# A change to a kernel

A Trainium2 kernel in raw Bass. Each change is traced through the code before it is run; then its result is given, and at the end why.

## The inputs

From the reference program:

~~~python
kernel_name = 'mk_gnn_preln_d2_gnn_r16_4a58ac'
~~~

The reference program's inputs, by name, type and shape:

~~~text
x: float32 [5000, 64]
src: int32 [165000]
dst: int32 [165000]
edge_attr_64: float32 [165000, 64]
edge_weight: float32 [165000]
L0_gnn_encW: float32 [64, 64]
L0_gnn_encb: float32 [64]
L0_gnn_eencW: float32 [64, 64]
L0_gnn_eencb: float32 [64]
L0_gnn_convW1: float32 [4, 64, 128]
L0_gnn_convb1: float32 [4, 128]
L0_gnn_convLnG: float32 [4, 128]
L0_gnn_convLnB: float32 [4, 128]
L0_gnn_convW2: float32 [4, 128, 64]
L0_gnn_convb2: float32 [4, 64]
L0_gnn_t: float32 [4]
L0_gnn_normG: float32 [4, 64]
L0_gnn_normB: float32 [4, 64]
L0_gnn_linW: float32 [64, 64]
L0_gnn_linb: float32 [64]
~~~

## The kernel

This version passes the check below. Parts that the changes do not touch are left out, as marked.

~~~python
from contextlib import ExitStack
import concourse.bass as bass
from concourse import mybir
F32 = mybir.dt.float32
BF16 = mybir.dt.bfloat16
I32 = mybir.dt.int32
ALU = mybir.AluOpType
ACT = mybir.ActivationFunctionType
AX_X = mybir.AxisListType.X
P = 128
N, D, E, L = 5000, 64, 165000, 4
D2 = 2 * D
NT = N // 125
NPAD = P * NT
K = 12
W = P * K
NW = 54
HALF = NW * W
LAST = 4
LW = NW - LAST // 2 + LAST
FULLW = LW - LAST
EPAD = 2 * HALF
GT = 4
NG = K // GT
# ... lines 25 to 35 left out
NC_CHUNK = 5
CT = NT // NC_CHUNK
MC = 10
MT = NT // MC
# ... lines 40 to 43 left out
ROWS = EPAD // W
ROWS_REAL = E // W
assert B_PARTS * K == B_REAL and NPAD == 5120 and CPART * CTILE == FLAT and ZCOLS * P * NW * L == EPAD * D
class Chain:
    def __init__(self, eng, sem, base=0):
        self.eng, self.sem, self.base, self.n = eng, sem, base, 0
    def __call__(self, ins):
        self.n += 1
        ins.then_inc(self.sem, 1)
        self.eng.wait_ge(self.sem, self.base + self.n)
def gnn(nc, x, src, dst, edge_attr, edge_weight, encW, encb, eencW, eencb, W1, b1, lnG, lnB, W2, b2,
# ... lines 55 to 58 left out
    src_tile, wgt_tile, lo_tile, hi_tile = (dram(f"{n}_tile", [EPAD]) for n in ("src", "wgt", "lo", "hi"))
# ... lines 60 to 62 left out
    h_tab = dram("h_tab", [NPAD, D])
# ... lines 64 to 67 left out
    with ExitStack() as whole:
        def sb(name, shape, dt=F32, ctx=whole):
            return ctx.enter_context(nc.sbuf_tensor(name, shape, dt))[tuple([slice(None)] * len(shape))]
        def sem(name):
            return whole.enter_context(nc.semaphore(name))
# ... lines 73 to 76 left out
        last_idx = sb("last_idx", [P, NT], I32)
        first_idx = sb("first_idx", [P, NT], I32)
        win_hot = sb("win_hot", [P, LW])
        patch_i = sb("patch_i", [P, 3], I32)
        cpen = sb("cpen", [1, 1])
        x_acc = sb("x_acc", [P, NT, D])
        xin = sb("xin", [P, NT, D])
        h_cur = sb("h_cur", [P, NT, D])
        W1s = sb("W1s", [D + 1, L, D2])
        W2s = sb("W2s", [D2, L, D])
        lnGs = sb("lnGs", [D2, L])
        lnBs = sb("lnBs", [D2, L])
        ln_eps = sb("ln_eps", [P, 1])
        b2s = sb("b2s", [P, L, D])
        nGs = sb("nGs", [P, L, D])
        nBs = sb("nBs", [P, L, D])
        ts = sb("ts", [P, L])
# ... lines 94 to 99 stand in the diff
        turn = whole.enter_context(nc.psum_tensor("turn", [P, 1024], F32))[:, :]
        ps = [bank[:, i * 512:(i + 1) * 512] for bank, count in ((zl, 3), (rx, 3), (turn, 2)) for i in range(count)]
        with ExitStack() as c:
            dflat_i = sb("dflat_i", [P, FLAT], I32, c)
# ... lines 104 to 108 left out
            row_i = sb("node_row_i", [P, P + 1], I32, c)
            row_t_i = sb("node_col_i", [P, NT], I32, c)
# ... lines 111 to 125 left out
            before = sb("before", [P, NT], F32, c)
# ... lines 127 to 143 left out
            cleared, pool_made, id_made = sem("cleared"), sem("pool_made"), sem("id_made")
            in_dst, in_par, in_x, in_enc, in_bfirst, in_cpen = (
                sem(f"in_{n}") for n in ("dst", "par", "x", "enc", "bfirst", "cpen"))
            out_tabs, out_dst, out_pen, out_h = (
                sem(f"out_{n}") for n in ("tabs", "dst", "pen", "h"))
            dst_f, pen_f, bcnt_ok, bcnt_ps, tiles_ok, cnt_ok = (
                sem(f"has_{n}") for n in ("dstf", "penf", "bcnt", "bcntps", "tiles", "cnt"))
            hots_ok, tiles_ps, end1_ok, prev_ps, before_ps = (
                sem(f"has_{n}") for n in ("hots", "tilesps", "end1", "prevps", "beforeps"))
            xnT_ps, xnT_sb, enc_ps, enc_sb = (
                sem(f"has_{n}") for n in ("xnTps", "xnTsb", "encps", "encsb"))
            g_cleared, norm_v, norm_a, norm_g = (sem(n) for n in ("g_cleared", "norm_v", "norm_a", "norm_g"))
            RG = 5
            in_rows = [sem(f"in_rows{i}") for i in range(RG)]
            set_step = sem("set_step")
            N_CLEAR = 7
            with nc.Block() as block:
# ... lines 161 to 171 stand in the diff
                    sp.wait_ge(pen_f, 1)
                    sp.dma_start(run_pen[0:EPAD].rearrange("(p i) -> p i", i=FLAT), pen[:, :]).then_inc(out_pen, 16)
                    sp.dma_start(run_pen[EPAD:EPAD + 16].unsqueeze(0), pen_end[:, :]).then_inc(out_pen, 16)
                    sp.wait_ge(out_pen, 32)
                    sp.dma_start(cpen_b[:, :], run_pen[HALF:HALF + 1].unsqueeze(0)).then_inc(in_cpen, 16)
                    for k in range(NC_CHUNK):
                        sp.wait_ge(enc_sb, k + 1)
                        sp.dma_start(h_tab.rearrange("(p t) d -> p t d", t=NT)[:, k * CT:(k + 1) * CT, :],
                                     h_cur[:, k * CT:(k + 1) * CT, :]).then_inc(out_h, 16)
                    sp.wait_ge(cleared, N_CLEAR)
                    sp.wait_ge(g_cleared, 1)
                    sp.dma_start(sums[ZROW:ZROW + P, 0:D], ones[:, 0:D]).then_inc(out_tabs, 16)
# ... lines 184 to 189 stand in the diff
                    g.dma_start(b_first_i[:, :], dst[HALF:HALF + 1].partition_broadcast(P)).then_inc(in_bfirst, 16)
                    g.iota(row_i[:, :], [[NT, P + 1]], 0, 0).then_inc(pool_made, 1)
                    g.iota(row_t_i[:, :], [[1, NT]], -NT, 0).then_inc(pool_made, 1)
                    g.iota(node_i[:, :], [[1, NT]], 0, NT).then_inc(pool_made, 1)
                    g.iota(win_i[:, 0:FULLW], [[W, FULLW]], HALF, 0).then_inc(pool_made, 1)
                    g.iota(win_i[:, FULLW:LW + 1], [[W // 2, LAST + 1]], HALF + FULLW * W, 0).then_inc(pool_made, 1)
# ... lines 196 to 208 left out
                                    ALU.mult).then_inc(norm_g, 1)
                    g.wait_ge(tiles_ok, 1)
                    g.wait_ge(out_dst, 32)
# ... lines 212 to 217 stand in the diff
                    for p0, p1 in ((0, 112), (112, N // NT)):
                        a.dma_start(h_cur[p0:p1, :, :].rearrange("p t d -> p (t d)"),
# ... lines 220 to 224 left out
                    a.dma_start(attrW[D:D2, D:D2], eencW).then_inc(in_par, 16)
                    with nc.allow_non_contiguous_dma("columns of parameters, once"):
                        a.dma_start(attrB[0:D, :], eencb.unsqueeze(1)).then_inc(in_par, 16)
                        a.dma_start(attrB[D:D2, :], eencb.unsqueeze(1)).then_inc(in_par, 16)
# ... lines 229 to 235 left out
                    for dest, v in ((nGs, normG), (nBs, normB)):
                        a.dma_start(dest[:, 0:L - 1, :].rearrange("p l d -> p (l d)"),
                                    v[1:L, :].rearrange("l d -> (l d)").partition_broadcast(P)).then_inc(in_par, 16)
                        a.dma_start(dest[:, L - 1, :], v[0, :].partition_broadcast(P)).then_inc(in_par, 16)
# ... lines 240 to 254 left out
                def _(pe):
# ... lines 256 to 295 left out
                def _(v):
# ... lines 297 to 360 left out
                    v.wait_ge(enc_sb, NC_CHUNK)
# ... lines 362 to 370 left out
                    link(v.tensor_tensor(win_hot[:, :], win_le[:, 0:LW], win_le[:, 1:LW + 1], ALU.subtract))
# ... lines 372 to 387 left out
                    link(v.tensor_copy(first_idx[:, :], before[:, :]))
                    link(v.scalar_tensor_tensor(out=cnt_t[:, :], in0=cnt_r[:, :], scalar=-1.0 - ZROW, in1=has[:, :],
# ... lines 390 to 404 stand in the diff
            u = [sb(f"u{i}", [P, W], F32, c) for i in range(2)]
            segmax = sb("segmax", [P, W], F32, c)
# ... lines 407 to 409 left out
            st_all = sb("st_all", [P, 2, 2, K, D2], F32, c)
# ... lines 411 to 413 left out
            wmax = sb("wmax", [P, LW], F32, c)
            wjunk = sb("wjunk", [P, LW], F32, c)
            wmean = sb("wmean", [P, 3, L], F32, c)
            tcur = sb("tcur", [P, 2], F32, c)
            ncur = sb("ncur", [P, 2, D], F32, c)
            lncur = sb("lncur", [D2, 2], F32, c)
            W1c = sb("W1c", [D + 1, D2], F32, c)
            W2c = sb("W2c", [D2, D], F32, c)
            prow = sb("prow", [1, 4, D2], F32, c)
# ... lines 423 to 426 left out
            ptmp = sb("ptmp", [1, 2, D], F32, c)
            pagg = sb("pagg", [1, 2, D], F32, c)
# ... lines 429 to 453 stand in the diff
                sem(n) for n in ("z_ps", "u_ok", "l_ok", "diff_ok", "ex_ok", "max_ok", "sums_ok", "back_ps", "back_sb"))
            dve_step, node_step, centre_step, den_ok, tcur_ok, gather_go = (
                sem(n) for n in ("dve_step", "node_step", "centre_step", "den_ok", "tcur_ok", "gather_go"))
            carry_ok, prow_ps, pold_in, pdiff_ok, pexp_ok, pnew_ok, patched = (
                sem(n) for n in ("carry_ok", "prow_ps", "pold_in", "pdiff_ok", "pexp_ok", "pnew_ok", "patched"))
            hin_ok, hinT_ps, hinT_sb, y_ps, ysum_ok, yroot_ok, y_ok, yT_ps, zT_sb, o_ps = (
                sem(n) for n in ("hin_ok", "hinT_ps", "hinT_sb", "y_ps", "ysum_ok", "yroot_ok", "y_ok", "yT_ps", "zT_sb",
                                 "o_ps"))
            x_ok, xsum_ok, xroot_ok, ha_ok, h_ok, tab_out = (
                sem(n) for n in ("x_ok", "xsum_ok", "xroot_ok", "ha_ok", "h_ok", "tab_out"))
            at_ps, at_sb, heads_zero, load_go = sem("at_ps"), sem("at_sb"), sem("heads_zero"), sem("load_go")
            BU, AU = NG, 2
            idx_last_in, feat_out = sem("idx_last_in"), [sem(f"feat_out{i}") for i in range(2)]
            FT0 = 16
            LAST_LISTS = sum(E - h * HALF - FULLW * W - s * W // 2 > 0 for s in range(LAST) for h in range(2))
            Z0, U0, L0, M0, S0, BP0, BS0, A0, D0 = DEPTH, NG, 2, 2, 2, 2 * BU, BU + 1, 2, 1
            PAIRS = LW // 2
            FULL_PAIRS = FULLW // 2
            XG_LAYER = 32 * GT * FULLW // DEPTH + 32 * GT // 2 * LAST // DEPTH
            dn_in = [xg_in[n // NG][n % NG] for n in range(MC)]
# ... lines 474 to 483 left out
            with nc.Block() as block:
                @block.sync
                def _(sp):
# ... lines 487 to 494 left out
                    def load_penalties(g, w, b):
                        sp.wait_ge(max_ok, g + 1)
                        sp.wait_ge(l_ok, g + 1)
                        sp.sem_inc(load_go, 1)
# ... lines 499 to 510 left out
                    def load_small(g, s, b, first):
                        sp.wait_ge(z_ps, g + 1 - 2 + Z0)
                        at_ = FULLW * W + s * W // 2
                        if first:
                            for h in range(2):
                                kept = min(max(E - h * HALF - at_, 0), W // 2)
                                n, begin = (kept // (K // 2), h * HALF + at_) if kept else (P, 0)
                                piece = slice(begin, begin + n * K // 2)
                                sp.dma_start(ea[b][0:n, h, 0:K // 2, :], edge_attr[piece, :].rearrange("(p k) f -> p k f", k=K // 2)
                                             ).then_inc(ea_in[b], 16)
                        else:
                            sp.dma_start(turned[b][:, :, 0:GC // 2], feat_v[FULLW + s, :, :, 0:GC // 2]).then_inc(ea_in[b], 16)
                        sp.wait_ge(max_ok, g + 1)
                        sp.wait_ge(l_ok, g + 1)
                        sp.sem_inc(load_go, 1)
                        for h in range(2):
# ... lines 527 to 537 stand in the diff
                            for h in range(2):
                                n = min(max(E - h * HALF - at_, 0), W // 2) // (K // 2)
                                if n:
                                    sp.dma_start(idx_last[0:n, s, h, :], src[h * HALF + at_:h * HALF + at_ + n * K // 2]
                                                 .rearrange("(p k) -> p k", k=K // 2)).then_inc(idx_last_in, 16)
                    halves = sums[0:EPAD, :].rearrange("(h x) c -> h x c", h=2)
                    def store_small(g, s, b):
                        sp.wait_ge(back_sb, BU * (g + 1) + BS0)
                        begin = FULLW * W + s * W // 2
                        sp.dma_start(halves[:, begin:begin + W // 2, :].rearrange("h (p k) c -> p h (k c)", k=K // 2),
                                     st[b][:, :, 0:K // 2, :].rearrange("p h k c -> p h (k c)")).then_inc(st_out[b], 16)
# ... lines 549 to 552 left out
                    head_pieces = run_head[0:EPAD, :].rearrange("(g p i) d -> g p (i d)", g=L * NW, p=P)
                    def clear(g):
                        sp.dma_start(head_pieces[g], zeros[:, :]).then_inc(heads_zero, 16)
                    def store_nodes(k):
# ... lines 557 to 578 stand in the diff
                                load(l * LW + 2 * i + 2 + b, 2 * i + 2 + b, b, first)
                                if first:
                                    keep_features(2 * i + b, b)
                                store(l * LW + 2 * i + b, 2 * i + b, b)
                                clear(l * NW + 2 * i + b)
                        for b in range(2):
                            load_small(l * LW + FULLW + b, b, b, first)
                            if first:
                                keep_features(FULLW - 2 + b, b)
                            store(l * LW + FULLW - 2 + b, FULLW - 2 + b, b)
                            clear(l * NW + FULLW - 2 + b)
                        for b in range(2):
                            load_small(l * LW + FULLW + 2 + b, 2 + b, b, first)
                            if first:
                                keep_features(FULLW + b, b, GT // 2)
                            store_small(l * LW + FULLW + b, b, b)
                            clear(l * NW + FULLW + b)
                        for b in range(2):
                            if first:
                                keep_features(FULLW + 2 + b, b, GT // 2)
                            store_small(l * LW + FULLW + 2 + b, 2 + b, b)
                        for b in range(2):
                            sp.wait_ge(st_out[b], 16 * PAIRS * (l + 1) + 32)
                        sp.dma_start(pold.rearrange("p a d -> p (a d)"), sums[bass.ds(last, 1), :]).then_inc(pold_in, 16)
                        sp.dma_start(hrow[:, :], h_tab[bass.ds(split, 1), :]).then_inc(pold_in, 16)
                        sp.wait_ge(pnew_ok, l + 1)
                        sp.dma_start(h_tab[bass.ds(split, 1), :], hnew[:, :]).then_inc(patched, 16)
                        sp.wait_ge(patched, 32 * l + 16)
                        sp.dma_start(h_cur[:, bass.ds(split_t, 1), :], h_tab.rearrange("(p t) d -> p t d", t=NT)
                                     [:, bass.ds(split_t, 1), :]).then_inc(patched, 16)
                        for b in range(2):
                            sp.wait_ge(feat_out[b], 16 * PAIRS + FT0)
                            load((l + 1) * LW + b, b, b, False)
                        for k in range(MC):
                            sp.wait_ge(h_ok, MC * l + k + 1)
                            store_nodes(k)
                    layer(0, True)
                    with sp.Fori(1, L) as l:
                        layer(l, False)
                    sp.wait_ge(tab_out, 16 * MC * L + 16)
                    sp.wait_ge(out_lists, 16 * 5)
                    sp.wait_ge(out_tabs, 16 * (2 + ACCS))
                    sp.wait_ge(heads_zero, 16 * L * NW)
                    for b in range(2):
                        sp.wait_ge(ea_in[b], 32 * PAIRS + 16 * (PAIRS * (L - 1) + 1))
                        sp.wait_ge(rp_in[b], rp_count(L, 0, GT))
                @block.gpsimd
                def _(g_):
                    def window(g, w, l, b, gt=GT, small=None):
                        if small is None:
                            g_.wait_ge(idx_ok, l * FULLW + w + 1)
                            g_.sem_inc(gather_go, 1)
                        for k in range(NG * gt):
                            if k == 0:
                                g_.wait_ge(z_ps, g + 1 - DEPTH + Z0)
                                g_.sem_inc(gather_go, 1)
                            for h in range(2):
# ... lines 636 to 648 stand in the diff
                            g_.wait_ge(st_out[b], 16 * PAIRS * (l + 1) + 32)
                            g_.sem_inc(gather_go, 1)
# ... lines 651 to 656 stand in the diff
                    pe.sem_inc(back_ps, BP0)
                    def forward(g, i, l, b, turn_, place, gt=GT):
                        pe.wait_ge(ea_in[b], ea_count(l, i))
                        first = isinstance(l, int)
                        for gr in range(NG if first else 0):
                            if gr == 0:
                                pe.wait_ge(at_sb, AU * g + A0)
                                pe.wait_ge(back_sb, BU * (g - 1) + BS0)
                            if gr == NG - 1:
                                pe.wait_ge(at_sb, AU * g + 1 + A0)
                            for j in range(gt):
                                for h in range(2):
                                    ins = pe.matmul(ps[6 + gr % 2][h * D:(h + 1) * D, j * P:(j + 1) * P],
                                                    ea[b][:, h, gr * gt + j, :], ident[:, :], start=True, stop=True)
                            if gr:
                                ins.then_inc(at_ps, 1)
                        pe.wait_ge(diff_ok, g + D0)
                        for gr in range(NG):
                            if first:
                                pe.wait_ge(at_sb, AU * g + max(gr, 1) + A0)
                            pe.matmul(ps[gr][:, 0:gt * P], attrW[:, :], (at if first else turned)[b][:, gr, 0:gt * P],
                                      start=True, stop=True)
                            pe.wait_ge(xg_in[place][gr], xg_count(l, turn_, gt, NG * place + gr))
# ... lines 680 to 684 left out
                    def back(g, b, gt=GT):
                        for r in range(2 * BU):
                            gr, s_ = r % NG, r // NG
# ... lines 688 to 699 left out
                    def layer(l):
# ... lines 701 to 714 left out
                        pe.wait_ge(back_sb, BU * (g0 + LW) + BS0)
# ... lines 716 to 719 left out
                        pe.wait_ge(u_ok, NG * (g0 + LW) + U0)
                        pe.wait_ge(patched, 32 * (l + 1))
                        base = MC * l
                        for k in range(MC + 1):
# ... lines 724 to 735 left out
                            if k < MC:
# ... lines 737 to 741 left out
                            if k:
# ... lines 743 to 745 left out
                                for j in range(MT):
                                    ins = pe.matmul(ps[2][:, j * D:(j + 1) * D], zT[:, j * P:(j + 1) * P], W2c[:, :],
                                                    start=True, stop=True)
                                ins.then_inc(o_ps, 1)
                    layer(0)
                    with pe.Fori(1, L) as l:
# ... lines 752 to 758 stand in the diff
                            a.dma_start(dest[r0:r1, :], lst[r0 * W:r1 * W].rearrange("(r i) -> r i", i=W)).then_inc(in_lists, 16)
                        a.dma_start(dest[ROWS_REAL:ROWS, 0:E - whole_rows], lst[whole_rows:E].unsqueeze(0)).then_inc(in_lists, 16)
                    a.sem_inc(u_ok, U0)
                    for b in range(2):
                        a.sem_inc(feat_out[b], FT0)
                    a.sem_inc(at_sb, A0)
                    a.sem_inc(l_ok, L0)
                    a.sem_inc(back_sb, BS0)
                    for b in range(2):
                        a.sem_inc(st_out[b], 32)
                    def logits(g, i, l, b, gt=GT):
                        width = NG * gt * P
                        banks = turn.rearrange("p (g c) -> p g c", g=2)
                        for n, (gr, count) in enumerate(((0, 2), (2, 1)) if isinstance(l, int) else ()):
# ... lines 773 to 776 left out
                            a.activation(at[b][:, gr:gr + count, 0:gt * P], banks[:, 0:count, 0:gt * P], ACT.Copy).then_inc(at_sb, 1)
# ... lines 778 to 788 left out
                    def empty(g, i, l, b, gt=GT):
                        a.wait_ge(st_out[b], 16 * (l * PAIRS + i) + 32)
                        for r in range(2 * BU):
                            gr, s_ = r % NG, r // NG
# ... lines 793 to 803 left out
                    def layer(l):
# ... lines 805 to 862 left out
                def _(v):
                    lists = idx_full.rearrange("p w h k -> p (w h k)")
                    v.wait_ge(idx_full_in, 32)
                    for b in range(DEPTH):
                        v.tensor_copy(idx[b].rearrange("p h k -> p (h k)"), lists[:, b * 2 * K:(b + 1) * 2 * K]).then_inc(idx_ok, 1)
                    v.sem_inc(max_ok, M0)
                    v.sem_inc(ha_ok, 1)
                    v.sem_inc(sums_ok, S0)
                    v.sem_inc(diff_ok, D0)
                    STEPS = 6
                    def next_lists(w, b):
                        v.tensor_copy(idx[b].rearrange("p h k -> p (h k)"), lists[:, bass.ds(w * 2 * K, 2 * K)]).then_inc(idx_ok, 1)
                    def window(g, w, i, l, b, place, width=W):
                        link = Chain(v, dve_step, g * STEPS)
                        v.wait_ge(l_ok, g + 1 + L0)
                        if width == W:
                            next_lists(w + DEPTH, place)
                        link(v.tensor_tensor_scan(rx[:, 0:width], rp[b][:, 0:width], zl[:, 0:width], carry[:, 0:1], ALU.min, ALU.max))
                        v.tensor_tensor_scan(segmax[:, 0:width][:, ::-1], rp[b][:, 1:width + 1][:, ::-1], rx[:, 0:width][:, ::-1], -BIG,
                                             ALU.min, ALU.max).then_inc(max_ok, 1)
                        v.wait_ge(max_ok, g + 1 + M0)
                        v.tensor_scalar(step[:, :], segmax[:, 0:1], carry[:, 0:1], 0.0, ALU.subtract, ALU.max)
                        v.tensor_copy(wmax[:, w:w + 1] if isinstance(w, int) else wmax[:, bass.ds(w, 1)], segmax[:, 0:1])
                        v.tensor_tensor(rx[:, 0:width], segmax[:, 0:width], zl[:, 0:width], ALU.subtract).then_inc(diff_ok, 1)
                        v.wait_ge(diff_ok, g + 1 + D0)
                        link(v.tensor_copy(carry[:, 0:1], segmax[:, width - 1:width]))
# ... lines 889 to 894 stand in the diff
                                                    op0=ALU.add, op1=ALU.mult))
                        v.tensor_tensor_scan(num[b][:, 0:width], keep[b][:, 0:width], rx[:, 0:width], start2[:, 1:2],
                                             ALU.mult, ALU.add).then_inc(sums_ok, 1)
                        v.wait_ge(sums_ok, g + 1 + S0)
                        link(v.tensor_copy(carry[:, 1:2], den[b][:, width - 1:width]))
# ... lines 900 to 905 stand in the diff
                    for n, (mat, parts, width) in enumerate(((W1s, D + 1, D2), (W2s, D2, D), (b2s, P, D))):
                        mean = wmean[0:parts, n, :]
                        link(v.tensor_reduce(mean, mat[:, :, :], AX_X, ALU.add))
                        link(v.tensor_scalar(mean, mean, 1.0 / width, None, ALU.mult))
                        link(v.tensor_tensor(mat[:, :, :], mat[:, :, :], mean.unsqueeze(2).broadcast_to([parts, L, width]),
                                             ALU.subtract))
                    v.memset(hinT[D:D + 1, :], 1.0)
                    def by_edge(t):
                        return t.rearrange("r (p j) -> r p j", j=K)
                    def by_tile(t):
                        return t.rearrange("r (j p) -> r p j", j=K)
# ... lines 917 to 919 left out
                    link(v.tensor_copy(by_edge(src_t), by_tile(src_i)))
                    v.tensor_copy(by_edge(off_t), by_tile(wgt_n))
                    link(v.tensor_scalar(lo_t[:, :], src_t[:, :], 1.0 / NT, 0.5 / NT - 0.5, ALU.mult, ALU.add))
# ... lines 923 to 925 left out
                    link(v.scalar_tensor_tensor(out=hi_t[:, :], in0=lo_t[:, :], scalar=-float(NT), in1=src_t[:, :],
# ... lines 927 to 934 left out
                        else:
                            ins.then_inc(lists_ok, 1)
# ... lines 937 to 944 stand in the diff
                    v.wait_ge(lin_ok, 1)
                    v.wait_ge(idx_full_in, 16 * 6)
                    with v.Fori(0, L) as l:
# ... lines 948 to 950 left out
                        v.tensor_copy(W1c[:, :], W1s[:, bass.ds(l, 1), :].rearrange("k l m -> k (l m)"))
                        v.tensor_copy(W2c[:, :], W2s[:, bass.ds(l, 1), :].rearrange("k l m -> k (l m)"))
                        v.wait_ge(ha_ok, MC * l + 1)
                        v.tensor_copy(ncur[:, 0:1, :], nGs[:, bass.ds(l, 1), :])
                        v.tensor_copy(ncur[:, 1:2, :], nBs[:, bass.ds(l, 1), :])
                        v.tensor_copy(lncur[:, 0:1], lnGs[:, bass.ds(l, 1)])
                        v.tensor_copy(lncur[:, 1:2], lnBs[:, bass.ds(l, 1)])
                        v.tensor_tensor(x_acc[:, :, :], x_acc[:, :, :], b2s[:, bass.ds(l, 1), :].broadcast_to([P, NT, D]),
                                        ALU.add)
                        link(v.tensor_copy(tcur[:, 0:1], ts[:, bass.ds(l, 1)]))
                        v.tensor_scalar(tcur[:, 1:2], tcur[:, 0:1], EPS, None, ALU.mult).then_inc(tcur_ok, 1)
                        with v.Fori(0, FULLW // DEPTH) as i:
                            for n in range(DEPTH):
                                window(l * LW + DEPTH * i + n, DEPTH * i + n, DEPTH // 2 * i + n // 2, l, n % 2, n)
                        for s in range(LAST):
                            window(l * LW + FULLW + s, FULLW + s, FULL_PAIRS + s // 2, l, s % 2, None, W // 2)
                        v.wait_ge(dve_step, (l + 1) * LW * STEPS)
# ... lines 968 to 972 left out
                        link(v.tensor_tensor(pmax[:, :], prow[:, 0, 0:D], prow[:, 3, D:D2], ALU.max))
                        v.tensor_tensor(pdiff[:, 0, :], pmax[:, :], prow[:, 0, 0:D], ALU.subtract)
                        v.tensor_tensor(pdiff[:, 1, :], pmax[:, :], prow[:, 3, D:D2], ALU.subtract).then_inc(pdiff_ok, 1)
# ... lines 976 to 981 left out
                        link(v.reciprocal(pagg[:, :, :], pair[:, :, 0, :]))
                        link(v.tensor_tensor(pagg[:, :, :], pair[:, :, 1, :], pagg[:, :, :], ALU.mult))
                        link(v.tensor_tensor(pagg[:, 0, :], pagg[:, 0, :], pagg[:, 1, :], ALU.subtract))
                        v.tensor_tensor(hnew[:, :], hrow[:, :], pagg[:, 0, :], ALU.add).then_inc(pnew_ok, 1)
                        base = MC * l
                        for k in range(MC + 3):
                            if k < MC:
                                cs = slice(k * MT, (k + 1) * MT)
                                v.wait_ge(dn_in[k], dn_count(l))
                                if k > 1:
                                    v.wait_ge(hinT_ps, base + k - 1)
                                agg = hin[:, k % 2, :, :]
                                link(v.reciprocal(agg, dn[:, cs, 0:D]))
                                v.tensor_tensor(agg, dn[:, cs, D:D2], agg, ALU.mult).then_inc(hin_ok, 1)
                            if 1 < k < MC + 2:
# ... lines 997 to 1000 left out
                            if 0 < k <= MC:
# ... lines 1002 to 1005 left out
                                v.tensor_tensor(y[:, :, :], ps[6 + (k - 1) % 2].rearrange("p (t d) -> p t d", d=D2),
                                                yinv.unsqueeze(2).broadcast_to([P, MT, D2]), ALU.mult).then_inc(y_ok, 1)
# ... lines 1008 to 1020 left out
        with ExitStack() as c:
# ... lines 1022 to 1055 left out
            fclr, ftri, ftrash, fT_ps, fT_sb, fo_ps, fo_ok, f_step, fh_ok, h2_out = (
                sem(f"f_{n}") for n in ("clr", "tri", "trash", "Tps", "Tsb", "ops", "ook", "step", "hok", "h2out"))
            fc_ok, fsum_ok, froot_ok = (sem(f"f_{n}") for n in ("centred", "sum", "root"))
            hd_in, ls_in, run_in = ([sem(f"{n}{i}") for i in range(2)] for n in ("hd_in", "ls_in", "run_in"))
            added = [sem(f"added{i}") for i in range(ACCS)]
            heads_out, hdT_ps, kept_ok, scan_ok, gh_ps, gh_sb = (
                sem(n) for n in ("heads_out", "hdT_ps", "kept_ok", "scan_ok", "gh_ps", "gh_sb"))
            eq_ok, merged_ps, v_sb, tgt_ok, m_step, scat_go, landed = (
                sem(n) for n in ("eq_ok", "merged_ps", "v_sb", "tgt_ok", "m_step", "scat_go", "landed"))
            z_ok, zsum_ps = sem("z_ok"), sem("zsum_ps")
            tab_in, tab_sum, out_ok = [sem("tab_in0"), sem("tab_in1")], sem("tab_sum"), sem("out_ok")
# ... lines 1067 to 1076 left out
            with nc.Block() as block:
                @block.sync
                def _(sp):
# ... lines 1080 to 1085 left out
                    def load_lists(w, b):
                        sp.wait_ge(scan_ok, NG * w - NG + SC0)
                        for h in range(2):
                            sp.dma_start(rp[b][h * D:(h + 1) * D, :], run_pen[bass.ds(h * HALF + w * W, W)]
                                         .partition_broadcast(D)).then_inc(run_in[b], 16)
                        sp.wait_ge(tgt_ok, w + 1)
                        sp.sem_inc(load_go, 1)
                        for h in range(2):
                            piece = bass.ds(h * HALF + w * W, W)
                            for dest, lst in ((sf, src_tile), (wl, wgt_tile), (lol, lo_tile), (hil, hi_tile)):
                                sp.dma_start(dest[b][:, h, :], lst[piece].rearrange("(p k) -> p k", k=K)).then_inc(ls_in[b], 16)
                            sp.dma_start(srcB[b][:, h, :], src_flat[bass.ds(h * HALF + w * W, W)]
                                         .partition_broadcast(P)).then_inc(ls_in[b], 16)
                    for b in range(2):
                        load_lists(b, b)
                    sp.wait_ge(fh_ok, MC)
# ... lines 1102 to 1121 left out
                    sp.dma_start(out.rearrange("(p t) d -> p (t d)", t=NT),
                                 xin[0:N // NT, :, :].rearrange("p t d -> p (t d)")).then_inc(out_ok, 16)
                    sp.wait_ge(out_ok, 16)
                @block.gpsimd
                def _(g_):
                    g_.sem_inc(landed, 1)
                    g_.iota(trash_i[:, :], [[1, 1]], TRASH, 1).then_inc(ftrash, 1)
                    g_.iota(row_i[:, :], [[1, P]], 0, 0).then_inc(ftrash, 1)
                    g_.wait_ge(fclr, 1)
                    g_.affine_select(out=tri[:, :], in_=tri[:, :], compare_op=ALU.is_gt, fill=0.0, base=0,
                                     pattern=[[-1, P]], channel_multiplier=1).then_inc(ftri, 1)
                    for t_ in range(NT):
                        if t_ % MT == 0:
                            g_.wait_ge(fh_ok, t_ // MT + 1)
                        g_.indirect_dma_start(run_head[:, :], bass.IndirectOffsetOnAxis(
                            ap=first_idx[:, t_:t_ + 1], axis=0), h_cur[:, t_, :], None).then_inc(heads_out, 16)
                    def scatter(w, b, first=False):
                        g_.wait_ge(tgt_ok, w + 1 + T0)
                        g_.sem_inc(scat_go, 1)
                        for t_ in range(ST):
                            if t_ % TB == 0:
                                g_.wait_ge(v_sb, NB * w + t_ // TB + 1 + V0)
                                g_.sem_inc(scat_go, 1)
                            i, r = t_ % ACCS, t_ // ACCS
                            if not first or r:
                                g_.wait_ge(added[i], 16 * (WRITES[i] * w + r))
                                g_.sem_inc(landed if t_ == ACCS - 1 else scat_go, 1)
                            elif t_ == ACCS - 1:
                                g_.sem_inc(landed, 1)
# ... lines 1151 to 1159 left out
                def _(pe):
                    pe.sem_inc(merged_ps, MP0)
                    pe.sem_inc(hdT_ps, HP0)
                    pe.sem_inc(gh_ps, GP0)
                    pe.sem_inc(zsum_ps, ZS0)
# ... lines 1165 to 1178 left out
                    pe.wait_ge(fo_ok, MC)
# ... lines 1180 to 1219 left out
                    def window(w, b, nxt, second):
                        for n in range(XT - 1):
                            if n < NB:
                                merge(w, b, n)
                            if n < NG - 1 and nxt is not None:
                                heads_of(w + 1, nxt, 1 - b, n + 1)
                            add_up(w, b, n)
                        if nxt is not None:
                            for g in range(NG):
                                rows_of(w + 1, 1 - b, g)
                        if second is not None:
                            heads_of(w + 2, second, b, 0)
                        add_up(w, b, XT - 1)
# ... lines 1233 to 1243 left out
                def _(a):
                    a.sem_inc(v_sb, V0)
                    a.sem_inc(gh_sb, GS0)
# ... lines 1247 to 1293 left out
                def _(v):
                    v.sem_inc(tgt_ok, T0)
                    v.sem_inc(scan_ok, SC0)
                    v.sem_inc(z_ok, Z0)
# ... lines 1298 to 1378 left out
                    def window(w, i, b, nxt):
                        link = Chain(v, m_step, (w + 1) * MS)
                        for n in range(XT):
                            spread_out(w, b, n)
                            if nxt is None:
                                continue
                            if n < NG:
                                spread(w + 1, 1 - b, n)
                            compare(w + 1, nxt, 1 - b, n, link)
                            if n == NG:
                                hots(w + 1, nxt, 1 - b, link)
                        if nxt is not None:
                            targets(w + 1, 1 - b, link)
                            assert link.n == MS, link.n
# ... lines 1393 to 1411 left out
                    for i in range(ACCS):
                        v.wait_ge(tab_in[i % 2], 16 * (i // 2 + 1))
                        v.tensor_tensor(xin[:, :, :], xin[:, :, :], tabs[i % 2][:, :, :], ALU.add).then_inc(tab_sum, 1)
# ... lines 1415 to 1437 left out
~~~

## The check

Each version is built for the chip and then run in the instruction-level simulator with its race detector on. The run must end, and the outputs must be finite and agree with the reference within bounds. A version can fail by a data race, a semaphore race, a deadlock, NaN or inf, wrong values, a read of memory that it has not written, or a refusal by the build. The simulator fills memory that was never written with NaN and refuses most reads of bytes that still belong to an earlier tile.

## Change 1, to the kernel above

~~~diff
--- before.py
+++ after.py
@@ -94,6 +94,11 @@
         linWs = sb("linWs", [D, D])
         linbs = sb("linbs", [P, D])
         stats = sb("stats", [P, 3, NT])
+        DEPTH = 4
+        idx_full = sb("idx_full", [P, FULLW + DEPTH, 2, K], I32)
+        xg = [sb("xg0", [P, K, 2, D])]
+        xg_in = [[sem(f"xg_in{i}_{gr}") for gr in range(NG)] for i in range(DEPTH)]
+        idx_full_in = sem("idx_full_in")
         zeros = sb("zeros", [P, ZCOLS])
         zl = whole.enter_context(nc.psum_tensor("zl", [P, W], F32))[:, :]
         rx = whole.enter_context(nc.psum_tensor("rx", [P, W], F32))[:, :]
@@ -161,11 +166,17 @@
                 @block.sync
                 def _(sp):
                     real = (P - 1) * FLAT
+                    def load_lists(place, w0, w1):
+                        for h in range(2):
+                            begin = h * HALF + w0 * W
+                            sp.dma_start(idx_full[:, place:place + w1 - w0, h, :], src[begin:begin + (w1 - w0) * W]
+                                         .rearrange("(w p k) -> p w k", p=P, k=K)).then_inc(idx_full_in, 16)
                     sp.wait_ge(cleared, 1)
                     for p0, p1 in ((0, 112), (112, P - 1)):
                         sp.dma_start(dflat_i[p0:p1, :], dst[p0 * FLAT:p1 * FLAT].rearrange("(p i) -> p i", i=FLAT)
                                      ).then_inc(in_dst, 16)
                     sp.dma_start(dflat_i[P - 1:P, 0:FLAT_REAL], dst[real:E].unsqueeze(0)).then_inc(in_dst, 16)
+                    load_lists(0, 0, DEPTH)
                     sp.wait_ge(dst_f, 1)
                     sp.dma_start(dst_tab[0:TILES, :].rearrange("(p j) e -> p (j e)", p=P), dflat[:, :]).then_inc(out_dst, 16)
                     sp.dma_start(dst_tab[TILES:TILES + 1, :], padrow[:, :]).then_inc(out_dst, 16)
@@ -184,6 +195,8 @@
                     sp.dma_start(sums[ZROW:ZROW + P, D:D2], zero[:, 0:D]).then_inc(out_tabs, 16)
                     for a in acc:
                         sp.dma_start(a.rearrange("(p t) d -> p (t d)", p=P), zero[:, :]).then_inc(out_tabs, 16)
+                    load_lists(DEPTH, DEPTH, FULLW)
+                    load_lists(FULLW, 0, DEPTH)
                     sp.wait_ge(out_h, 16 * NC_CHUNK)
                 @block.gpsimd
                 def _(g):
@@ -212,6 +225,12 @@
                     for t in range(NT):
                         g.indirect_dma_start(rows[:, t, :], None, dst_tab[:, :], bass.IndirectOffsetOnAxis(
                             ap=cnt_i[:, t:t + 1], axis=0)).then_inc(in_rows[t * RG // NT], 16)
+                    g.wait_ge(out_h, 16 * NC_CHUNK)
+                    g.wait_ge(idx_full_in, 32)
+                    for t in range(K):
+                        for h in range(2):
+                            g.indirect_dma_start(xg[0][:, t, h, :], None, h_tab[:, :], bass.IndirectOffsetOnAxis(
+                                ap=idx_full[:, 0, h, t:t + 1], axis=0)).then_inc(xg_in[0][t // GT], 16)
                 @block.scalar
                 def _(a):
                     a.wait_ge(cleared, 2)
@@ -390,15 +409,13 @@
                                                 op0=ALU.add, op1=ALU.mult))
                     link(v.tensor_scalar(cnt_t[:, :], cnt_t[:, :], float(ZROW), None, ALU.add))
                     link(v.tensor_copy(last_idx[:, :], cnt_t[:, :]))
-        DEPTH = 4
         with ExitStack() as c:
-            xg = [sb(f"xg{i}", [P, K, 2, D], F32, c) for i in range(DEPTH)]
+            xg += [sb(f"xg{i}", [P, K, 2, D], F32, c) for i in range(1, DEPTH)]
             ea = [sb(f"ea{i}", [P, 2, K, D], F32, c) for i in range(2)]
             at = [sb(f"at{i}", [P, NG, GC], F32, c) for i in range(2)]
             turned = [e.rearrange("p h k d -> p (h k d)").rearrange("p (g c) -> p g c", c=GC) for e in ea]
             idx = [sb(f"idx{i}", [P, 2, K], I32, c) for i in range(DEPTH)]
-            idx_full = sb("idx_full", [P, FULLW + DEPTH, 2, K], I32, c)
-            idx_ok, idx_full_in = sem("idx_ok"), sem("idx_full_in")
+            idx_ok = sem("idx_ok")
             idx_last = sb("idx_last", [P, LAST, 2, K // 2], I32, c)
             rp = [sb(f"rp{i}", [P, W + 1], BF16, c) for i in range(2)]
             keep = [sb(f"keep{i}", [P, W], BF16, c) for i in range(2)]
@@ -429,25 +446,25 @@
             hrow = sb("hrow", [1, D], F32, c)
             hnew = sb("hnew", [1, D], F32, c)
             dn = st_all.rearrange("p b h k c -> p (b h k) c")[:, 0:NT, :]
-            hin = sb("hin", [P, 2, MT, D], F32, c)
+            node_room = sb("node_room", [P, 3 * MT * P], F32, c)
+            hin = node_room[:, 0:MT * P].rearrange("p (n t d) -> p n t d", n=2, d=D)
             hinT = sb("hinT", [D + 1, MT * P], F32, c)
-            y = sb("y", [P, MT, D2], F32, c)
+            y = node_room[:, MT * P:2 * MT * P].rearrange("p (t d) -> p t d", d=D2)
             sqjunk = sb("sqjunk", [P, MT, D2], BF16, c)
             yroot = sb("yroot", [P, 2, MT], F32, c)
             xroot = sb("xroot", [P, 2, MT], F32, c)
             yinv = sb("yinv", [P, MT], F32, c)
             xinv = sb("xinv", [P, MT], F32, c)
-            zT = sb("zT", [D2, MT * P], F32, c)
+            zT = node_room[:, 2 * MT * P:3 * MT * P]
             src_i = segmax[0:ROWS, :].bitcast(I32)
             src_n = den[0][0:ROWS, :]
             wgt_n = den[1][0:ROWS, :]
-            src_t = xin.rearrange("p t d -> p (t d)")[0:ROWS, 0:W]
+            src_t = node_room[0:ROWS, 0:W]
             lo_t = num[0][0:ROWS, :]
             hi_t = num[1][0:ROWS, :]
             off_t = x_acc.rearrange("p t d -> p (t d)")[0:ROWS, 0:W]
             pads_ok, in_lists, list_step, lists_ok, out_lists, fx_in, lin_ok = (
                 sem(n) for n in ("pads_ok", "in_lists", "list_step", "lists_ok", "out_lists", "fx_in", "lin_ok"))
-            xg_in = [[sem(f"xg_in{i}_{gr}") for gr in range(NG)] for i in range(DEPTH)]
             ea_in, rp_in, st_out = (
                 [sem(f"{n}{i}") for i in range(2)] for n in ("ea_in", "rp_in", "st_out"))
             z_ps, u_ok, l_ok, diff_ok, ex_ok, max_ok, sums_ok, back_ps, back_sb = (
@@ -527,11 +544,6 @@
                             begin = h * HALF + at_
                             sp.dma_start(rp[b][h * D:(h + 1) * D, 0:W // 2 + 1], run_pen[begin:begin + W // 2 + 1]
                                          .partition_broadcast(D)).then_inc(rp_in[b], 16)
-                    def load_lists(place, w0, w1):
-                        for h in range(2):
-                            begin = h * HALF + w0 * W
-                            sp.dma_start(idx_full[:, place:place + w1 - w0, h, :], src[begin:begin + (w1 - w0) * W]
-                                         .rearrange("(w p k) -> p w k", p=P, k=K)).then_inc(idx_full_in, 16)
                     def load_small_lists():
                         for s in range(LAST):
                             at_ = FULLW * W + s * W // 2
@@ -557,22 +569,17 @@
                         sp.dma_start(h_tab.rearrange("(p t) d -> p t d", t=NT)[:, k * MT:(k + 1) * MT, :],
                                      h_cur[:, k * MT:(k + 1) * MT, :]).then_inc(tab_out, 16)
                     sp.sem_inc(tab_out, 16)
-                    load_lists(0, 0, DEPTH)
                     load(0, 0, 0, True)
                     load(1, 1, 1, True)
-                    sp.wait_ge(pads_ok, 3)
-                    load_lists(DEPTH, DEPTH, FULLW)
-                    load_lists(FULLW, 0, DEPTH)
+                    sp.wait_ge(pads_ok, 4)
                     load_small_lists()
+                    sp.dma_start(xin[0:N // NT, :, :].rearrange("p t d -> p (t d)"),
+                                 x.rearrange("(p t) d -> p (t d)", t=NT)).then_inc(fx_in, 16)
                     tiled = "(r i) -> r i"
                     sp.wait_ge(lists_ok, 1)
                     for n, (dest, lst) in enumerate(((src_flat, src_n), (src_tile, src_t), (wgt_tile, wgt_n), (lo_tile, lo_t),
                                                      (hi_tile, hi_t))):
                         sp.dma_start(dest.rearrange(tiled, i=W), lst[:, :]).then_inc(out_lists, 16)
-                    sp.wait_ge(out_lists, 16 * 5)
-                    sp.wait_ge(pads_ok, 4)
-                    sp.dma_start(xin[0:N // NT, :, :].rearrange("p t d -> p (t d)"),
-                                 x.rearrange("(p t) d -> p (t d)", t=NT)).then_inc(fx_in, 16)
                     def layer(l, first):
                         with sp.Fori(0, FULL_PAIRS - 1) as i:
                             for b in range(2):
@@ -636,13 +643,16 @@
                                 g_.indirect_dma_start(xg[b][:, k, h, :], None, h_tab[:, :], bass.IndirectOffsetOnAxis(
                                     ap=idx[b][:, h, k:k + 1] if small is None else idx_last[:, small, h, k:k + 1],
                                     axis=0)).then_inc(xg_in[b][k // gt], 16)
-                    with g_.Fori(0, L) as l:
-                        g_.wait_ge(tab_out, 16 * MC * l + 16)
-                        g_.sem_inc(gather_go, 1)
-                        g_.wait_ge(idx_last_in, 16 * LAST_LISTS)
-                        with g_.Fori(0, FULLW // DEPTH) as i:
+                    def layer(l):
+                        if not isinstance(l, int):
+                            g_.wait_ge(tab_out, 16 * MC * l + 16)
+                            g_.sem_inc(gather_go, 1)
+                        for b in range(1 if isinstance(l, int) else 0, DEPTH):
+                            window(l * LW + b, b, l, b)
+                        with g_.Fori(1, FULLW // DEPTH) as i:
                             for b in range(DEPTH):
                                 window(l * LW + DEPTH * i + b, DEPTH * i + b, l, b)
+                        g_.wait_ge(idx_last_in, 16 * LAST_LISTS)
                         for s in range(LAST):
                             window(l * LW + FULLW + s, None, l, s, GT // 2, s)
                         for b in range(2):
@@ -651,6 +661,9 @@
                         for t_ in range(NT):
                             g_.indirect_dma_start(dn[:, t_, :], None, sums[:, :], bass.IndirectOffsetOnAxis(
                                 ap=last_idx[:, t_:t_ + 1], axis=0)).then_inc(dn_in[t_ // MT], 16)
+                    layer(0)
+                    with g_.Fori(1, L) as l:
+                        layer(l)
                 @block.tensor
                 def _(pe):
                     pe.sem_inc(z_ps, Z0)
@@ -752,7 +765,7 @@
                         layer(l)
                 @block.scalar
                 def _(a):
-                    a.wait_ge(pads_ok, 3)
+                    a.wait_ge(pads_ok, 4)
                     whole_rows = ROWS_REAL * W
                     for dest, lst in ((src_i, src), (wgt_n, edge_weight)):
                         for r0, r1 in ((0, 96), (96, ROWS_REAL)):
@@ -889,6 +902,7 @@
                         v.wait_ge(ex_ok, g + 1)
                         link(v.tensor_scalar(start2[:, :], carry[:, 1:3], step[:, :], None, ALU.mult))
                         v.wait_ge(back_ps, BU * (g - 1) + BP0)
+                        v.wait_ge(out_lists, 16 * 5)
                         v.tensor_tensor_scan(den[b][:, 0:width], keep[b][:, 0:width], rx[:, 0:width], start2[:, 0:1],
                                              ALU.mult, ALU.add).then_inc(den_ok, 1)
                         link(v.scalar_tensor_tensor(out=rx[:, 0:width], in0=u[b][:, 0:width], scalar=EPS, in1=rx[:, 0:width],
@@ -900,6 +914,7 @@
                         link(v.tensor_copy(carry[:, 2:3], num[b][:, width - 1:width]))
                     v.memset(src_i[96:ROWS, :], 0).then_inc(pads_ok, 1)
                     v.memset(idx_last[:, :, :, :], 0).then_inc(pads_ok, 1)
+                    v.memset(xin[96:P, :, :], 0.0).then_inc(pads_ok, 1)
                     v.memset(wgt_n[96:ROWS, :], 0.0).then_inc(pads_ok, 1)
                     v.memset(ln_eps[:, :], LN_EPS)
                     link = Chain(v, centre_step)
@@ -937,8 +952,6 @@
                     PER_LAYER = 9 + MC * 4
                     v.wait_ge(lists_ok, 1)
                     v.memset(x_acc[:, :, :], 0.0)
-                    v.wait_ge(out_lists, 16 * 5)
-                    v.memset(xin[96:P, :, :], 0.0).then_inc(pads_ok, 1)
                     v.wait_ge(fx_in, 16)
                     v.tensor_tensor(xin[:, :, :], xin[:, :, :], linbs.unsqueeze(1).broadcast_to([P, NT, D]), ALU.add
                                     ).then_inc(lin_ok, 1)
~~~

### Trace

1. The hunks, in order.
- H1: `DEPTH`, `idx_full`, `xg[0]`, `xg_in` and `idx_full_in` move to the whole-kernel scope.
- H2: block 1 sync defines `load_lists` and issues `load_lists(0, 0, DEPTH)` after the `in_dst` loads.
- H3: block 1 sync issues `load_lists(DEPTH, DEPTH, FULLW)` and `load_lists(FULLW, 0, DEPTH)` before its `out_h` wait.
- H4: block 1 gpsimd gathers window 0 into `xg[0]` after waits on `out_h` and `idx_full_in`.
- H5: block 2 creates `xg1..3` and drops its local `idx_full`.
- H6: `hin`, `y`, `zT` and `src_t` become views of `node_room`; `src_t` leaves `xin`.
- H7, H8: block 2 sync loses the list loads, waits `pads_ok` 4, and loads `xin` before storing the lists.
- H9, H10: the gather loop is split; layer 0 skips window 0.
- H11: scalar waits `pads_ok` 4.
- H12: the vector window waits `out_lists` 80.
- H13, H14: the `xin` memset moves early; the old `out_lists` wait goes.

2. Sizes. LW = 54 - 2 + 4 = 56, FULLW = 52, W = 1536, NT = 40, MT = 4. `node_room` holds 3*4*128 = 1536 floats: `hin` 2*4*64 = 512, `y` 4*128 = 512, `zT` 512. `src_t` needs 108 rows of 1536 and fits exactly. In block 2 the growth is nil: 3 x 2048 B become 6144 B, and `xg[0]` and `idx_full` only change scope. Blocks 1 and 3 carry 6144 + 56*2*12*4 = 11520 B more. Their full allocations are left out, so no total can be formed.

3. Is `node_room` overwritten while `src_t` is being stored? Its store increments `out_lists`. `hin` and `y` are written by vector in the node phase, after all windows of the layer, and each window now holds `v.wait_ge(out_lists, 16 * 5)`. `zT` follows `y_ok` through the PE transpose. The value 80 is the whole sum of five stores, so no partial count is involved. Closed by that wait.

4. The stores also read `den[0]`, `den[1]`, `num[0]` and `num[1]`. In window 0 vector writes `rx`, `segmax`, `step`, `wmax`, `carry` and `start2` before the new wait, and `den` and `num` after it. `segmax` aliases `src_i`, which is not a stored source (`src_n` is `den[0]`). Can vector's wait deadlock? Sync issues the five stores after `lists_ok`, which vector raises before its loop, and they precede `layer(0, True)`. It cannot.

5. `pads_ok`: the increments are `src_i`, `idx_last`, `xin`, `wgt_n`, four in vector order. Scalar must have `wgt_n` zeroed before its DMA, so 4 is the right value. Sync's `xin` load covers partitions 0..124, overlapping the memset of 96..127, and comes after 4. `lin_ok`'s add waits `fx_in` 16. `off_t` is in `x_acc`, whose memset follows its vector reads and which no store uses. These are consistent.

6. The gather split. Layer 0 runs windows 1, 2, 3, then i = 1..12 gives 4..51, then four small ones. Window 1 waits `idx_ok` 2 and `z_ps` 1+1-4+4 = 2, met by Z0 = 4. Window 4 waits `idx_ok` 5, given by `next_lists(4, 0)` in vector's window 0. Window 0 in block 1 makes 24 gathers, 8 per group, 128 on each `xg_in[0][gr]`, as `window` would. For l = 1 the count `tab_out` >= 176 needs sync's 16 and all ten stores. `idx_last_in` is waited before the small windows, its first readers. The counts hold.

7. Block 1 gather source: `h_tab` rows come from five stores on `out_h`; gpsimd waits 16*5 = 80, their total. Window 0 ids are below 5000. The new gpsimd waits are last in its stream, and sync needs only earlier gpsimd work (`g_cleared`), so no cycle shows.

8. The index source. Gpsimd runs `g.wait_ge(idx_full_in, 32)` and then reads `idx_full[:, 0, h, t]`. The 32 is meant to be DMAs 1 and 2 (h = 0, 1 of places 0..3). Who else increments `idx_full_in`? DMAs 3 to 6 of H3, 64 more. What orders them after gpsimd's wait, or after completion of DMAs 1 and 2?

9. Sync between H2 and H3: `wait_ge(dst_f, 1)`, `pen_f`, `out_pen` 32, `enc_sb` k+1, `cleared`, `g_cleared`. None waits `idx_full_in`, and none of the printed signals comes from an engine that has waited on it. Gpsimd's wait comes only after `out_h` 80, while sync issues DMAs 3 to 6 before its own `out_h` wait. So all six can be in flight or finished at that wait; its value may be anything up to 96.

10. Could queue order rescue it? The Trainium skill's DMA page says completion is not FIFO per issuing engine, and that two DMAs in flight sharing one semaphore can satisfy a wait meant for the first through the second's engine completions. Here DMA 3 reaching 16 together with DMA 1 reaching 16 meets 32 with DMA 2 (h = 1) still unlanded.

11. Did the earlier version have that hole? There vector ran `v.wait_ge(idx_full_in, 32)`, then the copies, then the memsets raising `pads_ok`; sync ran `sp.wait_ge(pads_ok, 3)` before DMAs 3 to 6. That wait ordered the later increments after the first wait. H8 and H3 remove this link. Vector's 32 at the head of block 2 is loosened likewise: sync ends block 1 with only `out_h` waited. Vector's later wait for 16*6 covers everything but comes after the first copies.

12. Does timing hide it? DMAs 1 and 2 are issued long before DMAs 3 to 6, so values would likely be right in a plain run. The detector judges by ordering, however. The code elsewhere splits `in_rows` over five semaphores and `xg_in` by group, giving each partially awaited DMA set its own semaphore. The same hole also leaves the gather's read of `idx_full` unordered with DMA 2's write, a data race behind the same wait.

13. Weighing. `node_room`, `out_lists`, `pads_ok` and the window split hold. The remaining space risk in blocks 1 and 3 rests on unseen lines. The fault met first is the `idx_full_in` wait at 32, which six unordered DMA increments can meet; it exists on every run. The forecast is a semaphore race, with the resulting data race second and a pass possible only if the detector accepts the observed DMA order.

Verdict before the run: it fails with a semaphore race (chance of passing: 24 in 100).

### Result

The version passed the check. It also gave the right result on a Trainium2 chip.

## Why change 1 passed

A near version failed with a data race:

~~~text
RaceCondition: Single-core race (core 0)
WRITE(den0) without proper synchronization with prior op READ(den0) that updates out_lists to 16, but this WRITE only waited on out_lists >= 0. The prior op is SDMA packets on HWDGE queue of SP (qSPDynamicHW) engines 0,1,2,3,4,5,6,7,8,9,10,11 (#40 on engine 0).
Prior Instruction I-734 :  SP DMACopy wait:S[lists_ok]>=1 out=[dt.float32@src_flat_set:[[1536, 108], [1, 1536]]] in=[dt.float32@den0_set:[[1536, 108], [1, 1536]]] queue=qSPDynamicHW mode=Copy oob_is_err=True cce_op=AluOpType.bypass single_packet=False ant_dge_precooked=True  update:S[out_lists]+=16
[cut]
~~~

From that version to this one:

~~~diff
--- before.py
+++ after.py
@@ -903,4 +903,5 @@
                         link(v.tensor_scalar(start2[:, :], carry[:, 1:3], step[:, :], None, ALU.mult))
                         v.wait_ge(back_ps, BU * (g - 1) + BP0)
+                        v.wait_ge(out_lists, 16 * 5)
                         v.tensor_tensor_scan(den[b][:, 0:width], keep[b][:, 0:width], rx[:, 0:width], start2[:, 0:1],
                                              ALU.mult, ALU.add).then_inc(den_ok, 1)
@@ -997,5 +998,4 @@
                         v.tensor_tensor(hnew[:, :], hrow[:, :], pagg[:, 0, :], ALU.add).then_inc(pnew_ok, 1)
                         base = MC * l
-                        v.wait_ge(out_lists, 16 * 5)
                         for k in range(MC + 3):
                             if k < MC:
~~~

The near version's message names the store of `den0` to `src_flat` as the read and a later write of `den0` with "only waited on out_lists >= 0". That version held `v.wait_ge(out_lists, 16 * 5)` only after the windows, before the node loop. The windows write `den[b]` and `num[b]` earlier, while the list stores may still read them. Here the wait precedes the `den` scan, and 80 is the full total of five stores. It also precedes every node-phase write of `node_room`, which now holds `src_t`. The passing kernel had this wait before `v.memset(xin[96:P, :, :], 0.0)`, ahead of the windows.

The new `idx_full_in` wait for 32 also holds. Sync issues the first two list loads, then the `pen` store, then `sp.wait_ge(out_pen, 32)`, and only later the other four loads. By the Trainium skill's DMA page, 128 outer rows on both sides give 16 engines. Each engine's increment is a strongly ordered write, landing after all its earlier writes. The 32 is the total of the two stores on `out_pen`, so it implies that both first loads have landed, increments included. The later four cannot help meet the wait. How the simulator derives this is not printed.

The trace in hindsight. The forecast was wrong. Step 9 failed: it listed `out_pen` 32 among sync's waits, then concluded "So all six can be in flight or finished at that wait". It assumed that only a wait on `idx_full_in` could order the loads. The printed store `run_pen[0:EPAD].rearrange("(p i) -> p i", i=FLAT)` has 165888 / 1296 = 128 rows. It therefore uses all 16 engines on the same queue, after the loads, and its completion carries theirs.

Step 10 applied the page's warning about shared semaphores, which needs both DMAs in flight, and the `out_pen` wait stops that. Step 11 saw that the old `pads_ok` link had gone and missed its replacement; vector's wait for 32 is covered too. The data race in step 12 falls with the same argument, as does step 13's ranking. Steps 3 and 4 closed the `den`, `num` and `node_room` risk correctly; the `den` part of it is the fault that the near version showed.

To carry over. When list loads move ahead and an intermediate count of their semaphore is awaited, check whether a later DMA on the same queue that, like those loads, uses all 16 engines is awaited in full before more increments are issued. When a buffer is reused after a store, put the full-count wait before the first overwrite, here the `den` scan rather than the node loop.
